# A change to a kernel

A Trainium2 kernel in raw Bass. Each change is traced through the code before it is run; then its result is given, and at the end why.

## The inputs

The reference program's inputs, by name, type and shape:

~~~text
x: float32 [4096, 256]
adj: float32 [4096, 4096]
L0_gnn_W: float32 [256, 256]
L1_gnn_weight: float32 [256, 256]
L1_gnn_bias: float32 [256]
L2_gnn_W: float32 [256, 256]
L2_gnn_b: float32 [256]
L3_gnn_W1: float32 [512, 256]
L3_gnn_W2: float32 [512, 256]
~~~

## The kernel

This version passes the check below. Parts that the changes do not touch are left out, as marked.

~~~python
from contextlib import ExitStack
import concourse.bass as bass
import numpy as np
from concourse import mybir
N = 4096
F = 256
P = 128
NB = N // P
GB = 4
NG = NB // GB
NC = NB // GB
GR = GB * P
FB = F // P
LO = F + 2
MW = 2 * LO
LN_EPS = 1e-5
ADJ_EPS = 1e-8
NORM_EPS = 1e-8
TINY = 1.2e-38
ADJ_SCALE = 256.0
W_SCALE = 64.0
P_SCALE = 4096.0
GN_SCALE = 64.0
OWN = 5
WARM = [60, 60]
LEAD = 3
HALF = GB // 2
NH = NB // HALF
NUMS = 3
PRE = -1
ATT = 2
TURNED = 4
def build(nc, x, adj_t, w0, wg, bias_g, w2, bias_2, w3a, w3b, sent, out):
    f32, f16 = mybir.dt.float32, mybir.dt.float16
    ALU, ACT = mybir.AluOpType, mybir.ActivationFunctionType
    ctx = ExitStack()
    with ctx:
        def sb(name, shape, dt):
            return ctx.enter_context(nc.sbuf_tensor(name, shape, dt))
        def pb(name, shape, dt):
            return ctx.enter_context(nc.psum_tensor(name, shape, dt))
        def sem(name):
            return ctx.enter_context(nc.semaphore(name))
        xres = sb("xres", [P, NB, F], f32)
        mov = [sb(f"mov{i}", [P, NB, MW], f16) for i in range(2)]
        shared = sb("shared", [P, 2 * FB * N // 2], f32)
        gnT = shared[:, :].bitcast(f16).rearrange("p (m n) -> p m n", n=P)
        gnTq = shared[:, :].bitcast(f16).rearrange("p (j q n) -> p q j n", q=2 * FB, n=P)
        direct = shared[:, :].rearrange("p (b n) -> p b n", n=F)
        directT = shared[:, :].rearrange("p (q n) -> p q n", n=GR)
        wcols = [F, F, F, 2 * F, 2 * F]
        wofs = [sum(wcols[:i]) * FB for i in range(6)]
        wraw = [shared[:, wofs[i]:wofs[i + 1]].rearrange("p (f n) -> p f n", f=FB) for i in range(5)]
        wsp = sb("wsp", [P, 2, wofs[5]], f16)
        wpart = [[wsp[:, s, wofs[i]:wofs[i + 1]].rearrange("p (f n) -> p f n", f=FB) for s in range(2)]
                 for i in range(5)]
        weights_of = {PRE: wpart[0], 1: wpart[1], 2: wpart[2], 3: wpart[3], 4: wpart[4]}
        adj = sb("adj", [P, 2, GB, GR], f32)
        ahi = sb("ahi", [P, 2, GB, GR], f16)
        alo = sb("alo", [P, 2, GB, GR], f16)
        expo = sb("expo", [P, 4, HALF * GR], f32)
        nums = sb("nums", [P, NUMS, GR], f32)
        ring = [adj[:, i, :, :].rearrange("p b n -> p (b n)") for i in range(2)]\
            + [expo[:, 2 * i:2 * i + 2, :].rearrange("p b n -> p (b n)") for i in range(2)]
        ev = sb("ev", [P, GB, F + 1], f32)
        o = sb("o", [P, GB, F], f32)
        oT = o[:, :, :].rearrange("p b n -> p (b n)").rearrange("p (f n) -> p f n", f=FB)
        hsp = sb("hsp", [P, GB, 2, F], f16)
        o2 = nums[:, 0:2, :].rearrange("p b n -> p (b n)").rearrange("p (b n) -> p b n", b=GB)
        hsp2 = ev[:, :, :].rearrange("p b n -> p (b n)")[:, 0:GB * F].bitcast(f16)\
            .rearrange("p (b s n) -> p b s n", s=2, b=GB)
        own = sb("own", [P, GB, F], f32)
        hT = sb("hT", [P, GB * 2 * FB, P], f16)
        hTq = hT[:, :, :].rearrange("p (b q) n -> p q b n", q=2 * FB)
        bg = sb("bg", [P, F], f32)
        b2 = sb("b2", [P, F], f32)
        ident = sb("ident", [P, P], f16)
        ident32 = sb("ident32", [P, P], f32)
        diag = sb("diag", [P, NB], f32)
        d = sb("d", [P, NB], f32)
        dinv = sb("dinv", [P, NB], f32)
        dinv_w = sb("dinv_w", [P, NB], f32)
        neghalf = sb("neghalf", [P, NB], f32)
        stats = sb("stats", [P, GB, 6], f32)
        mv = sb("mv", [P, 2, GB, 2], f32)
        vare = sb("vare", [P, 2, GB], f32)
        rstd = sb("rstd", [P, 2, GB], f32)
        nmean = sb("nmean", [P, 2, GB], f32)
        shift = sb("shift", [P, 2, GB], f32)
        rowc = sb("rowc", [P, GB], f32)
        rowm = sb("rowm", [P, GB], f32)
        rowp = sb("rowp", [P, GB], f32)
        rden = sb("rden", [P, GB], f32)
        ssq = sb("ssq", [P, GB], f32)
        ssqc = sb("ssqc", [P, GB], f32)
        rnorm = sb("rnorm", [P, GB], f32)
        junk = sb("junk", [P, GB, F], f16)
        acc = pb("acc", [P, GB, GR], f32)
        psT = pb("psT", [P, 2, 2 * FB, P], f16)
        psW = pb("psW", [P, 2 * F], f32)
        psS = pb("psS", [P, 2, GR], f32)
        psT2 = psS[:, 0, :].bitcast(f16).rearrange("p (b q n) -> p b q n", b=2, q=2 * FB)
        psX = psT[:, :, :, :].rearrange("p b q n -> p (b q n)").bitcast(f32)
        w0_loaded = sem("w0_loaded")
        w_loaded = sem("w_loaded")
        b_loaded = sem("b_loaded")
        diag_loaded = sem("diag_loaded")
        x_loaded = [sem(f"x_loaded{q}") for q in range(NG)]
        adj_loaded = [sem(f"adj_loaded{s}") for s in range(4)]
        half_loaded = [sem(f"half_loaded{q}") for q in range(4)]
        exp_sent = [sem(f"exp_sent{q}") for q in range(4)]
        exp_back = [sem(f"exp_back{q}") for q in range(4)]
        stored = sem("stored")
        const_ready = sem("const_ready")
        ident_zero = sem("ident_zero")
        ones_ready = sem("ones_ready")
        w_hi = sem("w_hi")
        w_ready = sem("w_ready")
        diag_one = sem("diag_one")
        d_ready = sem("d_ready")
        split_hi = sem("split_hi")
        split_ready = sem("split_ready")
        chunk_done = sem("chunk_done")
        exp_ready = sem("exp_ready")
        sim_ready = sem("sim_ready")
        num_ready = sem("num_ready")
        num_hi = sem("num_hi")
        num_split = sem("num_split")
        block_done = sem("block_done")
        acc_ready = sem("acc_ready")
        cross_ready = sem("cross_ready")
        ev_ready = sem("ev_ready")
        own_ready = sem("own_ready")
        sum_ready = sem("sum_ready")
        row_ready = sem("row_ready")
        rowp_ready = sem("rowp_ready")
        dinv_ready = sem("dinv_ready")
        den_ready = sem("den_ready")
        scaled = sem("scaled")
        preact = sem("preact")
        x_ready = sem("x_ready")
        stats_ready = sem("stats_ready")
        passed = sem("passed")
        turning = sem("turning")
        mv_ready = sem("mv_ready")
        var_ready = sem("var_ready")
        rstd_ready = sem("rstd_ready")
        shift_ready = sem("shift_ready")
        normed = sem("normed")
        h_hi = sem("h_hi")
        h_ready = sem("h_ready")
        h_turned = sem("h_turned")
        hT_kept = sem("hT_kept")
        hT_landed = sem("hT_landed")
        small_ready = sem("small_ready")
        direct_ready = sem("direct_ready")
        mov_hi = sem("mov_hi")
        mov_ready = sem("mov_ready")
        ssq_ready = sem("ssq_ready")
        ssqc_ready = sem("ssqc_ready")
        rnorm_ready = sem("rnorm_ready")
        gn_hi = sem("gn_hi")
        gn_ready = sem("gn_ready")
        gnT_landed = sem("gnT_landed")
        ALL = [0, 1, 2, 3, 4, 5]
        NORM = [PRE, 1, 2, 3]
        TURN = [1, 2, 3]
        SMALL = [PRE, 1, 2, 3, 4]
        SELF = [0, 1]
        RES = [1, 2, 3, 5]
        SCALED = [1, 2, 3]
        DIRECT = [3, 4]
        MOVE = [PRE, 0, 1, 2, 3, 4]
        def at(passes, p, g, per=1, k=1):
            return (g + NG * passes.index(p)) * per + k
        CROSS = [1, 3, 5]
        PLAIN = [0, 1, 3, 4, 5]
        def chunk_no(p, g, c):
            return (g + NG * PLAIN.index(p)) * NC + c
        def computed(g, j):
            return j >= GB * g
        def turned(g, j):
            return GB if j < GB * g else (j - GB * g if j < GB * (g + 1) else 0)
        def is_sent(g, H):
            return H >= NH // NC * (g + 1)
        def exp_no(g, j):
            return sum(NB - GB * h for h in range(g)) + j - GB * g + 1
        def sent_no(g, H):
            return sum(is_sent(a, b) and b % 4 == H % 4 and (a, b) <= (g, H) for a in range(NG) for b in range(NH))
        def back_no(g, H):
            return sum(not computed(a, HALF * b) and b % 4 == H % 4 and (a, b) <= (g, H)
                       for a in range(NG) for b in range(NH))
        def exp_slot_free(eng, g, H):
            g, H = (g, H - 4) if H >= 4 else (g - 1, H - 4 + NH)
            if g < 0:
                eng.wait_ge(split_ready, chunk_no(ATT - 1, NG - 1, NC - 2 + H % 4 // 2) + 1)
                return
            if computed(g, HALF * H):
                eng.wait_ge(num_ready, g * NB + (GB * (g + 1) if turned(g, HALF * H + 1) else HALF * (H + 1)))
                if is_sent(g, H):
                    eng.wait_ge(exp_sent[H % 4], 32 * sent_no(g, H))
            else:
                eng.wait_ge(sim_ready, g * NB + HALF * (H + 1))
        def exp_of(j):
            return expo[:, j // HALF % 4, j % HALF * GR:(j % HALF + 1) * GR]
        def sent_rows(g, c):
            return 2 * P * (sum(NC - 1 - h for h in range(g)) + c - g - 1)
        def work(p, g):
            return (o2, hsp2, 1) if p == PRE and g % 2 else (o, hsp, 0)
        def small_bank(p, b):
            if p == TURNED:
                return (psW[:, :], psX, psS[:, 0, :], psS[:, 1, :])[b]
            if p == PRE:
                bank = (psW[:, :], psS[:, 1, :])[b // 2]
            elif p == 3:
                bank = psS[:, b // 2, :]
            else:
                bank = (psW[:, :], psX)[b // 2]
            return bank[:, (b % 2) * F:(b % 2 + 1) * F]
# ... lines 220 to 222 left out
            def load_x(q):
                sp.dma_start(xres[:, GB * q:GB * (q + 1), :].rearrange("p b n -> p (b n)"),
                             x[q * P:(q + 1) * P, :]).then_inc(x_loaded[q], 16)
            def load(p, g, c, first=False):
                if not first:
                    q, h, e = (p, g, c - 4) if c >= 4 else ((p, g - 1, c + 4) if not isinstance(g, int) or g > 0
                                                            else (p - 1, NG - 1, c + 4))
                    if q == ATT:
                        sp.wait_ge(num_ready, h * NB + (GB * (c + 7) if c < 2 else GB * (c + 5)))
                    else:
                        sp.wait_ge(split_ready, chunk_no(q, h, e) + 1)
                row = g * (NC * P) + c * P
                sp.dma_start(ring[c % 4], adj_t[bass.ds(row, P), :]).then_inc(adj_loaded[c % 4], 16)
            def store(g):
                sp.wait_ge(x_ready, at(RES, 5, g))
                sp.dma_start(out[bass.ds(g * GR, GR), :].rearrange("(b p) n -> p b n", p=P),
                             xres[:, bass.ds(g * GB, GB), :]).then_inc(stored, 16)
            def load_others():
                for src, dst in zip([wg, w2, w3a, w3b], wraw[1:]):
                    sp.dma_start(dst, src).then_inc(w_loaded, 16)
                with nc.allow_non_contiguous_dma(reason="the diagonal's elements lie apart"):
                    row = GB * GR
                    for r in range(GB):
                        src = bass.AP(adj_t.tensor, r * (GR + P), [[row + 1, P], [(NC + 1) * P * row, NG]])
                        sp.dma_start(diag[:, :].rearrange("p (q r) -> p q r", r=GB)[:, :, r], src)\
                            .then_inc(diag_loaded, 16)
                sp.dma_start(bg[:, :], bias_g[0:1, :].to_broadcast([P, F])).then_inc(b_loaded, 16)
                sp.dma_start(b2[:, :], bias_2[0:1, :].to_broadcast([P, F])).then_inc(b_loaded, 16)
            def turn_h(p, g):
                sp.wait_ge(h_ready, at(SMALL, p, g))
                sp.wait_ge(small_ready, at(SMALL, p, g - 1, 2, 2))
                sp.sem_inc(turning, 1)
                sp.dma_start_transpose(hT[:, :, :], hsp[:, :, :, :].rearrange("p b s n -> p (b s n)"))\
                    .then_inc(hT_landed, 16)
            def turn_gn(g):
                sp.wait_ge(gn_ready, at([1], 1, g, GB, GB))
                sp.sem_inc(turning, 1)
                sp.dma_start_transpose(gnT[:, bass.ds(g * GB * 2 * FB, GB * 2 * FB), :],
                                       hsp[:, :, :, :].rearrange("p b s n -> p (b s n)")).then_inc(gnT_landed, 16)
            def group(p, g, first=False, turned_rows=None):
                for c in range(2 if first else 0, NC):
                    load(p, g, c, first=first and c < 4)
                    if turned_rows is not None and c == 0:
                        turn_h(*turned_rows)
                    if turned_rows is not None and turned_rows[0] == 1 and c == 3:
                        turn_gn(turned_rows[1])
                    if first and c == 3:
                        load_others()
                    if p == 5 and c == 5 and not isinstance(g, int):
                        store(g - 1)
            def send(g, H):
                sp.wait_ge(exp_ready, exp_no(g, HALF * H + HALF - 1))
                k = H % 2 * HALF
                rows = sent_rows(g, H // 2)
                to = sent[rows:rows + 2 * P, k * GR // 2:(k + HALF) * GR // 2]
                for e in range(2):
                    sp.dma_start(to[e * P:(e + 1) * P, :].rearrange("p (b n) -> p b n", b=HALF),
                                 expo[:, H % 4, :].rearrange("p (b n) -> p b n", b=HALF)[:, :, e * GR // 2:(e + 1) * GR // 2])\
                        .then_inc(exp_sent[H % 4], 16)
# ... lines 282 to 299 left out
            load(0, 0, 0, first=True)
            load_x(2)
            load_x(3)
            load(0, 0, 1, first=True)
            for q in range(4, NG):
                load_x(q)
            for p in range(6):
                if p == ATT:
                    for g in range(NG):
                        for H in range(NH):
                            before = (g, H - 4) if H >= 4 else (g - 1, H - 4 + NH)
                            if before[0] >= 0 and is_sent(*before):
                                send(*before)
                            att_half(g, H)
                            if g == 0 and H == 1:
                                turn_h(1, NG - 2)
                            elif g == 0 and H == 3:
                                turn_gn(NG - 2)
                            elif g == 0 and H == 8:
                                turn_h(1, NG - 1)
                            elif g == 0 and H == 12:
                                turn_gn(NG - 1)
                            elif g > 0 and H == 11:
                                turn_h(ATT, g - 1)
                elif p in (1, 3):
                    group(p, 0)
                    group(p, 1, turned_rows=(ATT, NG - 1) if p == 3 else None)
                    with sp.Fori(2, NG) as g:
                        group(p, g, turned_rows=(p, g - 2))
                elif p == TURNED:
                    group(p, 0, turned_rows=(3, NG - 2))
                    group(p, 1, turned_rows=(3, NG - 1))
                    with sp.Fori(2, NG) as g:
                        group(p, g)
                else:
                    group(p, 0, first=p == 0)
                    with sp.Fori(1, NG) as g:
                        group(p, g)
            for b in range(GB):
                sp.wait_ge(x_ready, at(RES, 5, NG - 1, 1, b + 1))
                row = (NG - 1) * GR + b * P
                sp.dma_start(out[row:row + P, :], xres[:, (NG - 1) * GB + b, :]).then_inc(stored, 16)
            sp.wait_ge(stored, 16 * (NG - 1 + GB))
        @block.gpsimd
        def _(pool):
            nc.gpsimd.memset(ident[:, :], 0.0).then_inc(ident_zero, 1)
            nc.gpsimd.memset(neghalf[:, :], -0.5).then_inc(const_ready, 1)
            nc.gpsimd.memset(ident32[:, :], 0.0).then_inc(ident_zero, 1)
            pool.wait_ge(ident_zero, 2)
            nc.gpsimd.affine_select(out=ident32[:, :], in_=ident32[:, :], compare_op=ALU.not_equal, fill=1.0,
                                    base=0, pattern=[[-1, P]], channel_multiplier=1).then_inc(const_ready, 1)
            nc.gpsimd.affine_select(out=ident[:, :], in_=ident[:, :], compare_op=ALU.not_equal, fill=1.0,
                                    base=0, pattern=[[-1, P]], channel_multiplier=1).then_inc(const_ready, 1)
            pool.wait_ge(const_ready, 3)
            def rstd_of(p, g, u=0):
                pool.wait_ge(var_ready, at(NORM, p, g, 2, 2))
                nc.gpsimd.tensor_tensor(out=rstd[:, u, :], in0=vare[:, u, :], in1=neghalf[:, 0:GB], op=ALU.pow)\
                    .then_inc(rstd_ready, 1)
                pool.wait_ge(rstd_ready, at(NORM, p, g))
                nc.gpsimd.tensor_tensor(out=shift[:, u, :], in0=nmean[:, u, :], in1=rstd[:, u, :], op=ALU.mult)\
                    .then_inc(shift_ready, 1)
            def tail(p, g):
                if p in SELF:
                    pool.wait_ge(mov_ready, at(MOVE, p - 1, g, GB, GB))
                    if not (isinstance(g, int) and p == 0):
                        pool.wait_ge(sum_ready, at(SELF, p, g, 1, 0))
                    pool.wait_ge(split_ready, chunk_no(p, g, OWN) + 1)
                    rows = mov[p % 2][:, bass.ds(g * GB, GB), :]
                    nc.gpsimd.tensor_tensor(out=own[:, :, :], in0=rows[:, :, 0:F], in1=rows[:, :, LO:LO + F], op=ALU.add)\
                        .then_inc(own_ready, 1)
                if p == 0:
                    pool.wait_ge(row_ready, at([0], p, g, 2, 2))
                    nc.gpsimd.tensor_tensor(out=rowp[:, :], in0=rowc[:, :], in1=neghalf[:, 0:GB], op=ALU.pow)\
                        .then_inc(rowp_ready, 1)
                if p in NORM:
                    rstd_of(p, g)
                if p == 1:
                    for r in range(2):
                        pool.wait_ge(ssqc_ready, at([1], p, g, 2, r + 1))
                        nc.gpsimd.tensor_tensor(out=rnorm[:, 2 * r:2 * r + 2], in0=ssqc[:, 2 * r:2 * r + 2],
                                                in1=neghalf[:, 0:2], op=ALU.pow).then_inc(rnorm_ready, 1)
            with pool.Fori(0, NG, 2) as g:
                rstd_of(PRE, g, 0)
                rstd_of(PRE, g + 1, 1)
            pool.wait_ge(diag_one, 1)
            nc.gpsimd.tensor_tensor(out=d[:, :], in0=diag[:, :], in1=neghalf[:, :], op=ALU.pow).then_inc(d_ready, 1)
            for p in [0, 1, 2, 3]:
                if p == 0:
                    tail(0, 0)
                    with pool.Fori(1, NG) as g:
                        tail(p, g)
                else:
                    with pool.Fori(0, NG) as g:
                        tail(p, g)
        @block.tensor
        def _(pe):
            def product(p, g, c, b, k, first, last):
                jb = GB * c + k
                m = mov[p % 2]
                cols = slice(b * P, (b + 1) * P)
                hi, lo = ahi[:, c % 2, k, cols], alo[:, c % 2, k, cols]
                if p in CROSS:
                    both = m[:, jb, :].rearrange("p (s n) -> p s n", s=2)[:, :, 0:F]
                    nc.tensor.matmul(acc[:, b, :].rearrange("p (s n) -> p s n", s=2), hi, both, start=first, stop=False)
                    return nc.tensor.matmul(acc[:, b, 0:F], lo, m[:, jb, 0:F], start=False, stop=last)
                n = LO
                nc.tensor.matmul(acc[:, b, 0:n], hi, m[:, jb, 0:n], start=first, stop=False)
                nc.tensor.matmul(acc[:, b, 0:F], hi, m[:, jb, LO:LO + F], start=False, stop=False)
                return nc.tensor.matmul(acc[:, b, 0:n], lo, m[:, jb, 0:n], start=False, stop=last)
            def product_turned(g, c, f, k, first, last):
                m = mov[TURNED % 2][:, GB * c + k, :]
                hi, lo = m[:, f * P:(f + 1) * P], m[:, LO + f * P:LO + (f + 1) * P]
                nc.tensor.matmul(acc[:, f, :], hi, ahi[:, c % 2, k, :], start=first, stop=False)
                nc.tensor.matmul(acc[:, f, :], hi, alo[:, c % 2, k, :], start=False, stop=False)
                return nc.tensor.matmul(acc[:, f, :], lo, ahi[:, c % 2, k, :], start=False, stop=last)
            def turned_group(g, tp, tg):
                for c in range(NC):
                    pe.wait_ge(split_ready, chunk_no(TURNED, g, c) + 1)
                    moving_there(TURNED, g, c)
                    for b in range(GB):
                        f = b // (GB // FB)
                        half = range(b % (GB // FB) * FB, b % (GB // FB) * FB + FB)
                        if c == 0 and half[0] == 0:
                            if isinstance(g, int) and g == 0:
                                pe.wait_ge(ev_ready, at(ALL, TURNED - 1, NG - 1, GB, f + 1))
                            else:
                                pe.wait_ge(ev_ready, at(ALL, TURNED, g - 1, GB, GB // FB * (f + 1)))
                        for k in half:
                            last = product_turned(g, c, f, k, c == 0 and k == 0, c == NC - 1 and k == GB - 1)
                        if c == NC - 1 and half[-1] == GB - 1:
                            last.then_inc(acc_ready, GB // FB)
                        elif c < NC - 1 and b == GB - 1:
                            last.then_inc(chunk_done, 1)
                        if (c, b) in PLACES:
                            step(PLACES[c, b], tp, tg)
            def bank_free(p, g, b):
                if isinstance(g, int) and g == 0:
                    if p == TURNED + 1:
                        pe.wait_ge(ev_ready, at(ALL, TURNED, NG - 1, GB, min(GB // FB * (b + 1), GB)))
                    elif p > 0:
                        pe.wait_ge(ev_ready, at(ALL, p - 1, NG - 1, GB, b + 1))
                else:
                    pe.wait_ge(ev_ready, at(ALL, p, g - 1, GB, b + 1))
            def turn(g, r):
                pe.wait_ge(h_ready, at(SMALL, PRE, g))
                if g > 0:
                    pe.wait_ge(hT_kept, 2 * (g - 1) + r + 1)
                hsp, to = work(PRE, g)[1], psT2 if r == 1 else psT
                for q in range(2 * FB):
                    for b in range(2):
                        last = nc.tensor.transpose(to[:, b, q, :],
                                                   hsp[:, 2 * r + b, q // FB, (q % FB) * P:(q % FB + 1) * P],
                                                   ident[:, :])
                last.then_inc(h_turned, 1)
            def small(p, g, r):
                whi, wlo = weights_of[p]
                if p == TURNED:
                    pe.wait_ge(h_ready, at(SMALL, p, g))
                elif p == PRE:
                    pe.wait_ge(hT_kept, 2 * g + r + 1)
                else:
                    pe.wait_ge(hT_landed, 16 * at(TURN, p, g))
                if not isinstance(g, int) or g > 0:
                    pe.wait_ge(mov_ready, at(MOVE, p, g - 1, GB, 2 * r + 2))
                    if p == 1:
                        pe.wait_ge(gn_ready, at([1], p, g - 1, GB, GB))
                elif p > PRE:
                    pe.wait_ge(mov_ready, at(MOVE, p - 1, NG - 1, GB, 4))
                    if p == 2:
                        pe.wait_ge(gn_ready, at([1], 1, NG - 1, GB, 4))
                if p == 3:
                    for h in range(FB):
                        to = (psW[:, :], psX)[r][:, h * F:(h + 1) * F].rearrange("p (b n) -> p b n", b=2)
                        wc = slice(h * P, (h + 1) * P)
                        for f in range(FB):
                            hi, lo = hTq[:, f, 2 * r:2 * r + 2, :], hTq[:, FB + f, 2 * r:2 * r + 2, :]
                            nc.tensor.matmul(to, whi[:, f, wc], hi, start=f == 0, stop=False)
                            nc.tensor.matmul(to, whi[:, f, wc], lo, start=False, stop=False)
                            nc.tensor.matmul(to, wlo[:, f, wc], hi, start=False, stop=f == FB - 1)
                    whi, wlo = whi[:, :, F:2 * F], wlo[:, :, F:2 * F]
                for b in (2 * r, 2 * r + 1):
                    to = small_bank(p, b)
                    for f in range(FB):
                        hi, lo = hTq[:, f, b, :], hTq[:, FB + f, b, :]
                        nc.tensor.matmul(to, hi, whi[:, f, :], start=f == 0, stop=False)
                        nc.tensor.matmul(to, hi, wlo[:, f, :], start=False, stop=False)
                        last = nc.tensor.matmul(to, lo, whi[:, f, :], start=False, stop=f == FB - 1)
                last.then_inc(small_ready, 1)
            def step(name, p, g):
                if name == "W0W1":
                    small(p, g, 0)
                    small(p, g, 1)
                elif name == "T0T1":
                    turn(g, 0)
                    turn(g, 1)
                elif name == "W0":
                    small(p, g, 0)
                elif name == "W1":
                    small(p, g, 1)
            PLACES = {(5, 1): "W0W1"}
            START_PLACES = {(0, 0): [("W0", 1)], (0, 1): [("W1", 1)], (0, 2): [("T0T1", 2)], (0, 3): [("W0", 2)],
                            (1, 0): [("W1", 2), ("T0T1", 3)], (1, 1): [("W0", 3)], (1, 2): [("W1", 3)]}
            for q in range(4, NC):
                for i, name in enumerate(["T0T1", "W0", "W1"]):
                    START_PLACES[q - 2, i] = [(name, q)]
            ATT_PLACES = [{14: "W0W1"}, {23: "W0W1"}]
            def moving_there(p, g, c):
                if isinstance(g, int) and g == 0:
                    pe.wait_ge(mov_ready, at(MOVE, p - 1, c, GB, 4))
            def group(p, g, tp, tg):
                for c in range(NC):
# ... lines 511 to 526 left out
            def similarity(g, j):
# ... lines 528 to 544 left out
                H = j // HALF
# ... lines 546 to 583 left out
            def keep_warm(n):
                for _ in range(n):
                    nc.tensor.matmul(acc[:, GB - 1, 0:P], ident[:, :], ident[:, :], start=True, stop=True)
# ... lines 587 to 612 left out
        def _(act):
            act.dma_start(xres[:, 0:GB, :].rearrange("p b n -> p (b n)"), x[0:P, :]).then_inc(x_loaded[0], 16)
            act.dma_start(wraw[0], w0).then_inc(w0_loaded, 16)
            def hi_of_weights(part, loaded, count):
                act.wait_ge(loaded, count)
                nc.scalar.activation(wsp[:, 0, part], shared[:, part], ACT.Copy, scale=W_SCALE).then_inc(w_hi, 1)
            def split(p, g, c):
                act.wait_ge(adj_loaded[c % 4], at(PLAIN, p, g, 16 * NC // 4, (c // 4 + 1) * 16))
                first = isinstance(g, int) and g == 0
                if c >= 2:
                    act.wait_ge(chunk_done, at(PLAIN, p, g, NC - 1, c - 1))
                elif not (first and p == 0):
                    if c == 1:
                        act.wait_ge(acc_ready, at(ALL, p, g, GB, 0))
                    elif first and p == ATT + 1:
                        act.wait_ge(block_done, (NB - 1) * (NG - 1) + NB - GB)
                    else:
                        act.wait_ge(chunk_done, at(PLAIN, p, g, NC - 1, 0))
                nc.scalar.activation(ahi[:, c % 2, :, :].rearrange("p b n -> p (b n)"), ring[c % 4], ACT.Copy,
                                     scale=ADJ_SCALE)\
                    .then_inc(split_hi, 1)
            def ev_used(p, g):
                if p == 0:
                    act.wait_ge(sum_ready, at(SELF, p, g))
                    act.wait_ge(row_ready, at([0], p, g, 2, 2))
                else:
                    act.wait_ge(scaled, at(SCALED, p, g, GB, GB))
            def o_used(p, g):
                if p == 0:
                    act.wait_ge(mov_ready, at(MOVE, p, g, GB, GB))
                elif p == 5:
                    act.wait_ge(x_ready, at(RES, p, g))
                else:
                    act.wait_ge(h_ready, at(SMALL, p, g))
            def evacuate(p, g):
                if p == TURNED:
                    return
                first = isinstance(g, int) and g == 0
                if p in CROSS:
                    o_used(*((p - 1, NG - 1) if first else (p, g - 1)))
                elif not first:
                    ev_used(p, g - 1)
                elif p == ATT:
                    ev_used(0, NG - 1)
                for b in range(GB):
                    act.wait_ge(acc_ready, at(ALL, p, g, GB, b + 1))
                    if p in CROSS:
                        nc.scalar.activation(o[:, b, :], acc[:, b, F:2 * F], ACT.Copy, scale=1.0 / ADJ_SCALE)\
                            .then_inc(cross_ready, 1)
                    else:
                        nc.scalar.activation(ev[:, b, :], acc[:, b, 0:F + 1], ACT.Copy,
                                             scale=1.0 if p == ATT else 1.0 / ADJ_SCALE).then_inc(ev_ready, 1)
            def blocks(g, b, n=1):
                return bass.ds(g * GB + b, n)
            def hi_of_t(p, g):
                act.wait_ge(sum_ready, at(SELF, p, g))
                act.wait_ge(d_ready, 1)
                for b in range(GB):
                    nc.scalar.activation(mov[1][:, blocks(g, b), 0:F], o[:, b, :], ACT.Copy, scale=d[:, blocks(g, b)])\
                        .then_inc(mov_hi, 1)
            def hi_of_h(p, g):
                o, hsp, u = work(p, g)
                if p == TURNED:
                    act.wait_ge(ev_ready, at(ALL, p, g, GB, GB))
                    q, e = (p - 1, NG - 1) if isinstance(g, int) and g == 0 else (p, g - 1)
                    act.wait_ge(small_ready, at(SMALL, q, e, 2, 2))
                    for f in range(FB):
                        nc.scalar.activation(hTq[:, f, :, :], oT[:, f, :].rearrange("p (b n) -> p b n", n=P), ACT.Relu)\
                            .then_inc(h_hi, GB // FB)
                    return
                act.wait_ge(shift_ready, at(NORM, p, g))
                if p == PRE:
                    if g >= 2:
                        act.wait_ge(h_turned, 2 * (g - 2) + 2)
                elif not isinstance(g, int) or g > 0:
                    if p == 1:
                        act.wait_ge(gnT_landed, 16 * at([1], p, g - 1))
                    else:
                        act.wait_ge(hT_landed, 16 * at(TURN, p, g - 1))
                elif p == 1:
                    act.wait_ge(h_turned, 2 * NG)
                elif p == 2:
                    act.wait_ge(gnT_landed, 16 * NG)
                else:
                    act.wait_ge(hT_landed, 16 * at(TURN, p - 1, NG - 1))
                for b in range(GB):
                    nc.scalar.activation(hsp[:, b, 0, :], xres[:, blocks(g, b), :].rearrange("p a n -> p (a n)"),
                                         ACT.Relu, bias=shift[:, u, b:b + 1], scale=rstd[:, u, b:b + 1])\
                        .then_inc(h_hi, 1)
            def keep_hT(g, r):
                act.wait_ge(h_turned, 2 * g + r + 1)
                if g > 0:
                    act.wait_ge(small_ready, 2 * (g - 1) + r + 1)
                nc.scalar.activation(hT[:, 2 * r * 2 * FB:2 * (r + 1) * 2 * FB, :],
                                     (psT2 if r == 1 else psT)[:, :, :, :].rearrange("p b q n -> p (b q) n"), ACT.Copy)\
                    .then_inc(hT_kept, 1)
            def small_out(p, b):
                return small_bank(p, b)[:, -F:]
            def hi_of_small(p, g, r):
                act.wait_ge(small_ready, at(SMALL, p, g, 2, r + 1))
                if p == 3:
                    nc.scalar.activation(directT[:, bass.ds(g * FB, FB), 2 * P * r:2 * P * (r + 1)],
                                         (psW[:, :], psX)[r].rearrange("p (f n) -> p f n", f=FB), ACT.Copy,
                                         scale=1.0 / W_SCALE)\
                        .then_inc(direct_ready, 2)
                for b in (2 * r, 2 * r + 1):
                    if p == TURNED:
                        nc.scalar.activation(direct[:, blocks(g, b), :], small_bank(p, b)[:, 0:F], ACT.Copy, scale=1.0 / W_SCALE)\
                            .then_inc(direct_ready, 1)
                    if p == 1:
                        nc.scalar.activation(junk[:, b, :], small_out(p, b), ACT.Square, scale=1.0 / W_SCALE,
                                             accum_out=ssq[:, b:b + 1]).then_inc(ssq_ready, 1)
                    nc.scalar.activation(mov[(p + 1) % 2][:, blocks(g, b), 0:F], small_out(p, b), ACT.Copy,
                                         scale=dinv_w[:, blocks(g, b)] if p == 2 else 1.0 / W_SCALE)\
                        .then_inc(mov_hi, 1)
            def hi_of_gn(p, g, r):
                act.wait_ge(rnorm_ready, at([1], p, g, 2, r + 1))
                act.wait_ge(mov_ready, at(MOVE, p, g, GB, 2 * r + 2))
                act.wait_ge(hT_landed, 16 * at(TURN, p, g))
                for b in (2 * r, 2 * r + 1):
                    nc.scalar.activation(hsp[:, b, 0, :], small_out(p, b), ACT.Copy, scale=rnorm[:, b:b + 1])\
                        .then_inc(gn_hi, 1)
            def stage(name, p, g):
                if name == "ev":
                    evacuate(p, g)
                elif name == "h":
                    if p == 0:
                        hi_of_t(p, g)
                    elif p in SMALL:
                        hi_of_h(p, g)
                elif p in SMALL and name in ("W0", "W1"):
                    hi_of_small(p, g, int(name[1]))
                elif p == 1 and name in ("n0", "n1"):
                    hi_of_gn(p, g, int(name[1]))
            PLACES = {0: ["ev"], 4: ["h"], 6: ["W0", "W1"], 7: ["n0", "n1"]}
            ATT_PLACES = [{2: ["ev"], 10: ["h"], 15: ["W0"], 16: ["W1"], 18: ["n0"], 19: ["n1"]},
                          {2: ["ev"], 17: ["h"], 26: ["W0"], 27: ["W1"]}]
            def group(p, g, tp, tg):
                for c in range(NC):
                    split(p, g, c)
                    for name in PLACES.get(c, []):
                        stage(name, tp, tg)
            def exponential(g, j):
                H = j // HALF
                if j % HALF == 0:
                    exp_slot_free(act, g, H)
                act.wait_ge(sim_ready, g * NB + j + 1)
                first = turned(g, j) * P
                nc.scalar.activation(exp_of(j)[:, first:], psS[:, j % 2, first:], ACT.Exp,
                                     scale=1.0 / (GN_SCALE * GN_SCALE)).then_inc(exp_ready, 1)
            def hi_of_numerators(g, j):
                n = g * NB + j
                act.wait_ge(num_ready, n + 1)
                if n == 0:
                    act.wait_ge(chunk_done, 2 * NG * (NC - 1))
                elif n == GB:
                    act.wait_ge(acc_ready, 2 * NG * GB)
                elif n >= 2 * GB:
                    if (n - 2 * GB) % NB == NB - 1:
                        act.wait_ge(acc_ready, at(ALL, ATT, g, GB, 0))
                    else:
                        before = n - 2 * GB
                        act.wait_ge(block_done, before // NB * (NB - 1) + before % NB + 1)
                nc.scalar.activation(ahi[:, (j // GB) % 2, j % GB, :], nums[:, n % NUMS, :], ACT.Copy, scale=P_SCALE)\
                    .then_inc(num_hi, 1)
            def att_group(g, tp, tg):
                for j in range(NB):
                    if computed(g, j):
                        exponential(g, j)
                    if j > 0:
                        hi_of_numerators(g, j - 1)
                    elif g > 0:
                        hi_of_numerators(g - 1, NB - 1)
                    for name in ATT_PLACES[g > 0].get(j, []):
                        stage(name, tp, tg)
            stage("h", PRE, 0)
            hi_of_weights(slice(0, wofs[1]), w0_loaded, 16)
            split(0, 0, 0)
            for q in range(NG):
                keep_hT(q, 0)
                keep_hT(q, 1)
                stage("W0", PRE, q)
                if q + 1 < NG:
                    stage("h", PRE, q + 1)
                stage("W1", PRE, q)
                if q != 1:
                    split(0, 0, max(1, q))
            hi_of_weights(slice(wofs[1], wofs[5]), w_loaded, 16 * 4)
            for p in range(6):
                if p == ATT:
                    act.wait_ge(dinv_ready, 2 * NG)
                    for g in range(NG):
                        att_group(g, *((ATT, g - 1) if g else (1, NG - 1)))
                    hi_of_numerators(NG - 1, NB - 1)
                else:
                    if p > 0:
                        group(p, 0, p - 1, NG - 1)
                    with act.Fori(1, NG) as g:
                        group(p, g, p, g - 1)
            stage("ev", 5, NG - 1)
        @block.vector
        def _(dve):
            for i in range(2):
                nc.vector.memset(mov[i][:, :, F:LO], 1.0).then_inc(ones_ready, 1)
            def blocks(g, b, n=1):
                return bass.ds(g * GB + b, n)
            def split(p, g, c):
                dve.wait_ge(split_hi, chunk_no(p, g, c) + 1)
                nc.vector.scalar_tensor_tensor(alo[:, c % 2, :, :].rearrange("p b n -> p (b n)"),
                                               ring[c % 4], ADJ_SCALE,
                                               ahi[:, c % 2, :, :].rearrange("p b n -> p (b n)"),
                                               ALU.mult, ALU.subtract).then_inc(split_ready, 1)
            def add_cross(p, g, b):
                dve.wait_ge(cross_ready, at(CROSS, p, g, GB, b + 1))
                nc.vector.scalar_tensor_tensor(o[:, b, :], acc[:, b, 0:F], 1.0 / ADJ_SCALE, o[:, b, :],
                                               ALU.mult, ALU.add).then_inc(ev_ready, 1)
            def add_direct(g):
                before = (TURNED - 1, NG - 1) if isinstance(g, int) and g == 0 else (TURNED, g - 1)
                dve.wait_ge(h_ready, at(SMALL, *before))
                dve.wait_ge(direct_ready, at(DIRECT, TURNED - 1, g, GB, GB))
                for f in range(FB):
                    dve.wait_ge(acc_ready, at(ALL, TURNED, g, GB, GB // FB * (f + 1)))
                    nc.vector.scalar_tensor_tensor(oT[:, f, :], acc[:, f, :], 1.0 / ADJ_SCALE,
                                                   directT[:, bass.ds(g * FB + f, 1), :].rearrange("p a n -> p (a n)"),
                                                   ALU.mult, ALU.add).then_inc(ev_ready, GB // FB)
            def epilogue(p, g):
# ... lines 839 to 852 left out
                if p == 1:
                    for b in range(GB):
                        nc.vector.tensor_scalar(o[:, b, :], o[:, b, :], d[:, blocks(g, b)], None, ALU.mult)\
                            .then_inc(scaled, 1)
                elif p == 2:
# ... lines 858 to 862 left out
                elif p == 3:
                    for b in range(GB):
                        nc.vector.scalar_tensor_tensor(o[:, b, :], o[:, b, :], dinv[:, blocks(g, b)], b2[:, :],
                                                       ALU.mult, ALU.add).then_inc(scaled, 1)
                else:
                    dve.wait_ge(direct_ready, at(DIRECT, p - 1, g, GB, GB))
                    nc.vector.tensor_tensor(o[:, :, :], o[:, :, :], direct[:, blocks(g, 0, GB), :], ALU.add)\
                        .then_inc(preact, 1)
            def residual(p, g):
                rows = xres[:, blocks(g, 0, GB), :]
                if p in SCALED:
                    dve.wait_ge(scaled, at(SCALED, p, g, GB, GB))
                elif p == 5:
                    dve.wait_ge(preact, at([5], p, g))
                if p == 2:
                    nc.vector.tensor_tensor(rows, o[:, :, :], rows, ALU.add).then_inc(x_ready, 1)
                elif p in RES:
                    nc.vector.scalar_tensor_tensor(rows, o[:, :, :], 0.0, rows, ALU.max, ALU.add).then_inc(x_ready, 1)
            def norm_stats(p, g):
# ... lines 882 to 887 left out
                for b in range(GB):
                    nc.vector.bn_stats(stats[:, b, :], xres[:, blocks(g, b), :].rearrange("p a n -> p (a n)"))\
                        .then_inc(stats_ready, 1)
                dve.wait_ge(stats_ready, at(NORM, p, g, GB, GB))
# ... lines 892 to 897 left out
            def normalise(p, g):
                o, _, u = work(p, g)
                dve.wait_ge(rstd_ready, at(NORM, p, g))
                for b in range(GB):
                    nc.vector.tensor_scalar(o[:, b, :], xres[:, blocks(g, b), :].rearrange("p a n -> p (a n)"),
                                            mv[:, u, b, 0:1], rstd[:, u, b:b + 1], ALU.subtract, ALU.mult)\
                        .then_inc(normed, 1)
# ... lines 905 to 918 left out
            def lo_of_t(p, g):
                for b in range(GB):
                    dve.wait_ge(mov_hi, at(MOVE, p, g, GB, b + 1))
                    nc.vector.scalar_tensor_tensor(mov[1][:, blocks(g, b), LO:LO + F], o[:, b, :], d[:, blocks(g, b)],
                                                   mov[1][:, blocks(g, b), 0:F], ALU.mult, ALU.subtract)\
                        .then_inc(mov_ready, 1)
                dve.wait_ge(rowp_ready, at([0], p, g))
                nc.vector.tensor_tensor(dinv[:, blocks(g, 0, GB)], rowp[:, :], rowm[:, :], ALU.mult)\
                    .then_inc(dinv_ready, 1)
                nc.vector.scalar_tensor_tensor(dinv_w[:, blocks(g, 0, GB)], rowp[:, :], 1.0 / W_SCALE, rowm[:, :],
                                               ALU.mult, ALU.mult).then_inc(dinv_ready, 1)
            def small_out(p, b):
                return small_bank(p, b)[:, -F:]
            def lo_of_small(p, g, r):
                for b in (2 * r, 2 * r + 1):
                    dve.wait_ge(mov_hi, at(MOVE, p, g, GB, b + 1 if p == TURNED else 2 * r + 2))
                    m = mov[(p + 1) % 2]
                    nc.vector.scalar_tensor_tensor(m[:, blocks(g, b), LO:LO + F], small_out(p, b),
                                                   dinv_w[:, blocks(g, b)] if p == 2 else 1.0 / W_SCALE,
                                                   m[:, blocks(g, b), 0:F], ALU.mult, ALU.subtract)\
                        .then_inc(mov_ready, 1)
            def guard_norm(p, g, r):
                dve.wait_ge(ssq_ready, at([1], p, g, GB, 2 * r + 2))
                nc.vector.tensor_scalar(ssqc[:, 2 * r:2 * r + 2], ssq[:, 2 * r:2 * r + 2], NORM_EPS * NORM_EPS, None,
                                        ALU.max).then_inc(ssqc_ready, 1)
            def lo_of_gn(p, g, r):
                for b in (2 * r, 2 * r + 1):
                    dve.wait_ge(gn_hi, at([1], p, g, GB, 2 * r + 2))
                    nc.vector.scalar_tensor_tensor(hsp[:, b, 1, :], small_out(p, b), rnorm[:, b:b + 1],
                                                   hsp[:, b, 0, :], ALU.mult, ALU.subtract).then_inc(gn_ready, 1)
            def stage(name, p, g):
# ... lines 950 to 977 left out
            PLACES = {0: ["ev"], 1: ["epi"], 2: ["x", "stats"], 3: ["norm"], 4: ["h"], 6: ["W0", "W1"], 7: ["n0", "n1"]}
            ATT_PLACES = [{2: ["ev"], 4: ["epi"], 6: ["x"], 7: ["stats"], 9: ["norm"], 10: ["h"], 15: ["W0"], 16: ["W1"],
                           18: ["n0"], 19: ["n1"]},
                          {4: ["epi"], 8: ["x"], 11: ["stats"], 14: ["norm"], 17: ["h"], 26: ["W0"], 27: ["W1"]}]
            def group(p, g, tp, tg):
                for c in range(NC):
                    split(p, g, c)
                    for name in PLACES.get(c, []):
                        stage(name, tp, tg)
# ... lines 987 to 1004 left out
            def lo_of_numerators(g, j):
                n = g * NB + j
                dve.wait_ge(num_hi, n + 1)
                nc.vector.scalar_tensor_tensor(alo[:, (j // GB) % 2, j % GB, :], nums[:, n % NUMS, :], P_SCALE,
                                               ahi[:, (j // GB) % 2, j % GB, :], ALU.mult, ALU.subtract)\
                    .then_inc(num_split, 1)
            def att_group(g, tp, tg):
                for j in range(NB):
                    numerators(g, j)
                    if j > 0:
                        lo_of_numerators(g, j - 1)
                    elif g > 0:
                        lo_of_numerators(g - 1, NB - 1)
                    for name in ATT_PLACES[g > 0].get(j, []):
                        stage(name, tp, tg)
            def lo_of_weights(part, n):
                dve.wait_ge(w_hi, n)
                nc.vector.scalar_tensor_tensor(wsp[:, 1, part], shared[:, part], W_SCALE, wsp[:, 0, part],
                                               ALU.mult, ALU.subtract).then_inc(w_ready, 1)
            for name in ["stats", "norm", "h"]:
# ... lines 1025 to 1066 left out
def kernel(x, adj, L0_gnn_W, L1_gnn_weight, L1_gnn_bias, L2_gnn_W, L2_gnn_b, L3_gnn_W1, L3_gnn_W2):
    import concourse.bacc as bacc
    from concourse.bass_utils import run_bass_kernel_spmd
    def rows_on_partitions(w):
        return w.reshape(-1, P, w.shape[1]).transpose(1, 0, 2)
    def halves(w):
        return rows_on_partitions(np.concatenate([w[:F], w[F:]], axis=1))
# ... lines 1074 to 1086 left out
    for name, a in arrays.items():
        arrays[name] = np.ascontiguousarray(a)
        aps[name] = nc.dram_tensor(f"in_{name}", a.shape, mybir.dt.from_np(a.dtype), kind="ExternalInput").ap()
    out = nc.dram_tensor("out", (N, F), mybir.dt.float32, kind="ExternalOutput").ap()
    sent = nc.dram_tensor("sent", (NC * (NC - 1) * P, 2 * GR), mybir.dt.float32, kind="Internal").ap()
# ... lines 1092 to 1095 left out
~~~

## The check

Each version is built for the chip and then run in the instruction-level simulator with its race detector on. The run must end, and the outputs must be finite and agree with the reference within bounds. A version can fail by a data race, a semaphore race, a deadlock, NaN or inf, wrong values, a read of memory that it has not written, or a refusal by the build. The simulator fills memory that was never written with NaN and refuses most reads of bytes that still belong to an earlier tile.

## Change 1, to the kernel above

~~~diff
--- before.py
+++ after.py
@@ -11,7 +11,7 @@
 NC = NB // GB
 GR = GB * P
 FB = F // P
-LO = F + 2
+LO = F + 8
 MW = 2 * LO
 LN_EPS = 1e-5
 ADJ_EPS = 1e-8
@@ -94,7 +94,6 @@
         ssq = sb("ssq", [P, GB], f32)
         ssqc = sb("ssqc", [P, GB], f32)
         rnorm = sb("rnorm", [P, GB], f32)
-        junk = sb("junk", [P, GB, F], f16)
         acc = pb("acc", [P, GB, GR], f32)
         psT = pb("psT", [P, 2, 2 * FB, P], f16)
         psW = pb("psW", [P, 2 * F], f32)
@@ -402,7 +401,7 @@
                     both = m[:, jb, :].rearrange("p (s n) -> p s n", s=2)[:, :, 0:F]
                     nc.tensor.matmul(acc[:, b, :].rearrange("p (s n) -> p s n", s=2), hi, both, start=first, stop=False)
                     return nc.tensor.matmul(acc[:, b, 0:F], lo, m[:, jb, 0:F], start=False, stop=last)
-                n = LO
+                n = F + 2
                 nc.tensor.matmul(acc[:, b, 0:n], hi, m[:, jb, 0:n], start=first, stop=False)
                 nc.tensor.matmul(acc[:, b, 0:F], hi, m[:, jb, LO:LO + F], start=False, stop=False)
                 return nc.tensor.matmul(acc[:, b, 0:n], lo, m[:, jb, 0:n], start=False, stop=last)
@@ -720,7 +719,7 @@
                         nc.scalar.activation(direct[:, blocks(g, b), :], small_bank(p, b)[:, 0:F], ACT.Copy, scale=1.0 / W_SCALE)\
                             .then_inc(direct_ready, 1)
                     if p == 1:
-                        nc.scalar.activation(junk[:, b, :], small_out(p, b), ACT.Square, scale=1.0 / W_SCALE,
+                        nc.scalar.activation(mov[(p + 1) % 2][:, blocks(g, b), 0:F], small_out(p, b), ACT.Square, scale=1.0 / W_SCALE,
                                              accum_out=ssq[:, b:b + 1]).then_inc(ssq_ready, 1)
                     nc.scalar.activation(mov[(p + 1) % 2][:, blocks(g, b), 0:F], small_out(p, b), ACT.Copy,
                                          scale=dinv_w[:, blocks(g, b)] if p == 2 else 1.0 / W_SCALE)\
~~~

### Trace

1. Diff, in order.
   - `LO = F + 2` becomes `F + 8`: 258 to 264, so `MW` goes from 516 to 528. It touches both `mov` tensors and every `LO` slice.
   - `junk` `[P, GB, F]` f16 is removed.
   - In `product`, `n = LO` becomes `n = F + 2`: matmul widths into `acc`.
   - In `hi_of_small` for p = 1, the elementwise output of the Square goes to `mov[0][:, blocks(g, b), 0:F]` instead of `junk[:, b, :]`. `accum_out=ssq[:, b:b + 1]` and `ssq_ready` stay.

2. Space. The two `mov` tensors held 2 * 32 * 516 * 2 = 66048 bytes per partition and now hold 2 * 32 * 528 * 2 = 67584, which is 1536 more. `junk` gave back 4 * 256 * 2 = 2048. The net is 512 bytes less, so there is no new shortage.

3. Layout of a block. Columns 0:256 hold the high half, 256:264 the ones, 264:520 the low half, and 520:528 are never written. Does anything printed read 520:528? The cross form splits 528 into two runs of 264 and takes `[:, :, 0:F]`, giving 0:256 and 264:520. `product_turned` reads `LO + f * P` for f = 0, 1, giving 264:392 and 392:520. The Pool `own` add reads `LO:LO + F`. None reaches 520.

4. Ones. `nc.vector.memset(mov[i][:, :, F:LO], 1.0)` now writes 256:264 in all 32 blocks. `product` reads 0:258, inside columns 0:264. The matmul writes `acc[:, b, 0:258]`, 1032 bytes of a 2048-byte bank, exactly the old width. `evacuate` reads 0:257, which is covered. The low-half matmul still adds into 0:256 after the first one set those columns. The row sum keeps its value.

5. Alignment. `LO` starts 528 bytes into a block of 1056 bytes, both multiples of 4 and of the f16 size. Operand starts stay legal.

6. Is `junk` still named anywhere? Its only printed use was the Square, now changed. Parts of `similarity`, `numerators`, `epilogue` and `stage` are left out and cannot be checked for `junk` or `LO`; nothing is concluded from them.

7. Square output against other engines. For p = 1, `(p + 1) % 2` is 0, so `mov[0]` is written. At g = 0, blocks 0 to 3 were last read by pass 0 products and by Pool's `own` for pass 0. The stage runs behind `small_ready` at `at(SMALL, 1, 0, 2, r + 1)`, the same wait that guards the Copy that already wrote these bytes. PE reaches that small product during pass 1, after pass 0's products. At g = 3, b = 0 is block 12, and the last group ends at block 31. Pass 1 products read `mov[1]`. No other engine gains a conflict, because the Copy of the same block already had the same neighbours.

8. Values. The f16 range of the squares is that of `junk` before. `ssq` comes from the fp32 accumulator output, so the storage rounding does not enter it. DVE waits `mov_hi` to `2 * r + 2` before reading the block's high half, so it is meant to see the Copy's data. Sequential values would be right.

9. Square against its neighbour on the same engine. For r = 0, b = 0, ACT issues:
   `nc.scalar.activation(mov[(p + 1) % 2][:, blocks(g, b), 0:F], ..., ACT.Square, ...).then_inc(ssq_ready, 1)`
   and next:
   `nc.scalar.activation(mov[(p + 1) % 2][:, blocks(g, b), 0:F], small_out(p, b), ACT.Copy, ...).then_inc(mov_hi, 1)`.
   Both write the same 512 bytes per partition. Is there an ACT wait between them? None. `ssq_ready` goes from 0 to 1 at the Square, but its only printed waiter is `guard_norm` on DVE, which comes later. The same pair repeats for b = 1, 2, 3 and for every g.

10. Does queue order suffice? The Trainium skill's ScalarE page says back-to-back ACTIVATEs overlap by about 93 ns, and its VectorE page warns that a same-engine dependency through memory is not made safe by the pipeline. The ACT queue is strict FIFO, but the skill does not state that an earlier ACTIVATE's writes have all landed before a later one's. The two writes therefore have no completion edge.

11. How does the printed code treat such pairs? Pool waits `ident_zero` to 2 before rewriting `ident` in place. `junk` had a separate row for each of the four b, so neighbouring Squares never shared an output. Across groups, `hi_of_gn` waits on `rnorm_ready`, which follows `ssqc_ready` and `ssq_ready`, so the Squares are complete before their rows are reused. The new pair lacks any such chain.

12. Weighing. Space, widths, ones and cross-engine order hold. The exposed point is the unordered pair of writes to `mov[0]` from Square and Copy, met at the first pass 1 small stage on every schedule. A detector that demands completion order within an engine would report it as a data race. If FIFO order is accepted for two writes, the values come out right and the version passes. The forecast leans to the race.

Verdict before the run: it fails with a data race (chance of passing: 40 in 100).

### Result

The version failed with a data race.

~~~text
RaceCondition: Single-core race (core 0)
WRITE(mov0) without proper synchronization with prior op WRITE(mov0) which is Activation instruction #236, but this WRITE is only synchronized with Activation instructions through #234.
Prior Instruction I-11243 : ACT Activation out=[dt.float16@mov0_set:R[Activation_tmp_11241][[16896, 128], [1, 256]], dt.float32@ssq_set:[[4, 128], [1, 1]]] in=[dt.float32@psW_set:[[512, 128], [1, 256]], 0, 0.015625, 0] func=ActivationFunctionType.Square  update:S[ssq_ready]++1
Current Instruction I-11244 : ACT Activation out=[dt.float16@mov0_set:R[Activation_tmp_11241][[16896, 128], [1, 256]]] in=[dt.float32@psW_set:[[512, 128], [1, 256]], 0, 0.015625, 0] func=ActivationFunctionType.Copy  update:S[mov_hi]++1
~~~

## Trying a fix

Step 9 found it: Square #236 and the following Copy both write `mov0`, while the Copy is synchronized only through #234. The repair makes ACT wait for that Square's own `ssq_ready` increment before the Copy; this keeps `junk` out and covers every b, r and g.

~~~diff
--- before.py
+++ after.py
@@ -722,4 +722,5 @@
                         nc.scalar.activation(mov[(p + 1) % 2][:, blocks(g, b), 0:F], small_out(p, b), ACT.Square, scale=1.0 / W_SCALE,
                                              accum_out=ssq[:, b:b + 1]).then_inc(ssq_ready, 1)
+                        act.wait_ge(ssq_ready, at([1], p, g, GB, b + 1))
                     nc.scalar.activation(mov[(p + 1) % 2][:, blocks(g, b), 0:F], small_out(p, b), ACT.Copy,
                                          scale=dinv_w[:, blocks(g, b)] if p == 2 else 1.0 / W_SCALE)\
~~~

The count at([1], p, g, GB, b + 1) is g * GB + b + 1, exactly reached by the Square just issued, so the Copy follows its completion and nothing can deadlock. The next Square's increment is ordered after the wait. Readers of `mov[0]` see the same final Copy as before, and space is unchanged. The remaining risk is a second race of the Square with a reader in a left-out line, though the Copy already faced the same readers. Chance of passing: 91 in 100.

The patched version passed the check.

The pass confirms that a wait on the Square's own `ssq_ready` increment removes the reported race and that no second fault stood behind it in this check; the patched version was not run on a chip. The patch cures the fault: the Copy now starts after the Square has completed. It gives up the possible overlap of that pair, and keeps `junk` removed and `LO = F + 8`.

## Why change 1 failed

The rule that decides the case comes from the message: a second ScalarE write to the same bytes needs evidence, from a wait or an explicit drain, that the first has completed, although one engine issues both. Before the change, `junk` gave the Square bytes of its own, so the pair needed no such evidence.

For a chip the matter is open (not run). The ScalarE queue is strict FIFO and back-to-back ACTIVATEs overlap by about 93 ns; these two facts alone do not settle the order in which the two writes land.

The trace in hindsight. The forecast was right, and for the real cause: steps 9 and 11 decide the case, and both hold. Step 10 leaned on a VectorE warning that the page measures for a read after a write, so it did not settle two writes. The result settles the doubt in step 12: this checker demands completion evidence between two ScalarE writes to one place. Step 6 left the hidden parts open; the patched version passed without touching them.

To carry over. When a discarded elementwise output is moved into a live buffer, check every other access to those bytes, the next instruction on the same engine included. Where two ScalarE instructions write the same bytes, look for a wait or an explicit drain between them that proves the first complete, for example a wait on its own increment or through a chain that starts there, as in step 11, since this checker does not take ScalarE's issue order as completion.
